# A change to a kernel

A Trainium2 kernel in raw Bass. Each change is traced through the code before it is run; then its result is given, and at the end why.

## The inputs

From the reference program:

~~~python
kernel_name = 'mk_dlrm_tower_d1_rec_r8_8e6c21'
~~~

The reference program's inputs, by name, type and shape:

~~~text
r_dense_features: float32 [2048, 128]
ids: int32 [2048, 26]
tbl_0: float32 [12500, 128]
tbl_1: float32 [1250, 128]
tbl_2: float32 [12500, 128]
tbl_3: float32 [125000, 128]
tbl_4: float32 [12500, 128]
tbl_5: float32 [12500, 128]
tbl_6: float32 [1000, 128]
tbl_7: float32 [1250, 128]
tbl_8: float32 [1250, 128]
tbl_9: float32 [1000, 128]
tbl_10: float32 [1250, 128]
tbl_11: float32 [12500, 128]
tbl_12: float32 [1250, 128]
tbl_13: float32 [12500, 128]
tbl_14: float32 [12500, 128]
tbl_15: float32 [1000, 128]
tbl_16: float32 [1000, 128]
tbl_17: float32 [1000, 128]
tbl_18: float32 [1000, 128]
tbl_19: float32 [12500, 128]
tbl_20: float32 [1000, 128]
tbl_21: float32 [1250, 128]
tbl_22: float32 [1000, 128]
tbl_23: float32 [1250, 128]
tbl_24: float32 [1250, 128]
tbl_25: float32 [1000, 128]
W_top1: float32 [607, 512]
b_top1: float32 [512]
W_top2: float32 [512, 256]
b_top2: float32 [256]
W_top3: float32 [256, 1]
~~~

## The kernel

This version passes the check below.

~~~python
from collections import namedtuple
from contextlib import ExitStack
import concourse.bass as bass
from concourse import mybir
F32 = mybir.dt.float32
F32R = mybir.dt.float32r
I32 = mybir.dt.int32
ALU = mybir.AluOpType
ACT = mybir.ActivationFunctionType
P = 128
LOOKED_UP = (6, 9, 15, 16, 17, 18, 20, 22, 25)
GATHERED = tuple(f for f in range(26) if f not in LOOKED_UP)
FEATURES = 1 + len(GATHERED) + len(LOOKED_UP)
ROWS = 1 + len(GATHERED)
LOOKUPS = len(LOOKED_UP)
PAIRS = FEATURES * (FEATURES - 1) // 2
LATER = FEATURES - 1
BANK = 512
TILES = 4
SIZES = (2, 4, 4, 4, 2)
CHUNK = TILES * P
GROUP = 4
GROUPS = P // GROUP
TALL = GROUP * FEATURES
QUAD = 32
ACROSS = (GROUP - 1) * QUAD + QUAD - 4
TURN = BANK // P
TURNS = -(-ROWS // TURN)
UNIT = 8
UNITS = GROUPS // UNIT
COLS_TURNS = -(-LATER // TURN)
K_PAIRS = 3
PK = PAIRS // K_PAIRS
K1 = 1 + K_PAIRS
K_ROWS = 8
HOTS = LOOKUPS * K_ROWS
H1_SLOTS = 2
HOT_SLOTS = 4
ID_SLOTS = 2
ID_BANKS = 1
FIRST_TILES = (0, 1, TILES)
RING_ROWS = 44
RING_TILES = 3
LATE = 6
LATE_BLOCKS = {("columns", 6): 4, ("pairs", 2): 4, **{("layer1", n): 4 for n in range(4)}}
BLOCKS = {
    2: {("unit", 0, 1): 6, ("unit", 0, 2): 6, ("unit", 0, 3): 6, ("unit", 1, 0): 7, ("unit", 1, 1): 7,
        ("unit", 1, 2): 8, ("unit", 1, 3): 8, **LATE_BLOCKS},
    4: {("unit", 0, 1): 2, ("unit", 0, 2): 3, ("unit", 0, 3): 3, **{("unit", 1, u): 4 for u in range(UNITS)},
        **{("unit", t, u): 3 for t in (2, 3) for u in range(UNITS)}, **LATE_BLOCKS},
}
assert all(sum(blocks.values()) == HOTS and sum(n for step, n in blocks.items() if step[0] == "unit") == LATE * K_ROWS
           for blocks in BLOCKS.values())
LAYER2_AFTER = ((), (0,), (), (1, 2))
DMA = 16
SPREAD = 112
Chunk = namedtuple("Chunk", "n first tiles")
CHUNKS = [Chunk(n, sum(SIZES[:n]), tiles) for n, tiles in enumerate(SIZES)]
def width(chunk):
    return chunk.tiles * P
def groups_in(chunk):
    return chunk.tiles * GROUPS
def steps_of(tiles):
    return ([("unit", t, u) for t in range(tiles) for u in range(UNITS)] + [("columns", g) for g in range(COLS_TURNS)]
            + [("pairs", k) for k in range(K_PAIRS)] + [("layer1", n) for n in range(4)])
def offset(row):
    return row * FEATURES - row * (row + 1) // 2
def turn_range(g):
    return g * TURN, min((g + 1) * TURN, ROWS)
def turns_before(u, awaited):
    if awaited and u >= UNITS - 1:
        return range(TURNS - 1, TURNS - 1 + (u == UNITS))
    return range(-(-u * TURNS // UNITS), min(-(-(u + 1) * TURNS // UNITS), TURNS))
def turns_until(row):
    return row // ROWS * TURNS + row % ROWS // TURN + 1
def blocks_before(chunk, step):
    steps = steps_of(chunk.tiles)
    return sum(BLOCKS[chunk.tiles].get(before, 0) for before in steps[:steps.index(step)])
def blocks_after(chunk, *step):
    first = blocks_before(chunk, step)
    return range(first, first + BLOCKS[chunk.tiles].get(step, 0))
def hots_after(chunk, *step):
    blocks = blocks_after(chunk, *step)
    first = 0 if step == ("unit", 0, 0) else min(blocks.start + HOT_SLOTS, HOTS)
    return range(first, min(blocks.stop + HOT_SLOTS, HOTS))
def dlrm_tower(nc, dense, ids, ids_t, tables, w1, b1, w2, b2, w3, out):
    B, D = dense.shape
    H1, H2 = w1.shape[1], w2.shape[1]
    N1, N2 = H1 // P, H2 // P
    tiles = sum(SIZES)
    RK = tables[LOOKED_UP[0]].shape[0] // K_ROWS
    assert D == P and PK * K_PAIRS == PAIRS and B == tiles * P
    assert all(tables[f].shape[0] == RK * K_ROWS for f in LOOKED_UP) and K_ROWS % HOT_SLOTS == 0
    first_pair, dense_again = D, D + PAIRS
    COLS_STEPS = (-(-COLS_TURNS // 2), COLS_TURNS // 2)
    with ExitStack() as ctx:
        def sb(name, shape, dt=F32):
            return ctx.enter_context(nc.sbuf_tensor(name, shape, dt))
        def sem(name):
            return ctx.enter_context(nc.semaphore(name))
        ident = sb("ident", [P, P])
        w1_hi = sb("w1_hi", [P, K1, H1], F32R)
        w1_lo = sb("w1_lo", [P, K1, H1], F32R)
        w2_hi = sb("w2_hi", [P, N1, H2], F32R)
        w2_lo = sb("w2_lo", [P, N1, H2], F32R)
        w3_sb = sb("w3_sb", [P, N2])
        b1_sb = sb("b1_sb", [P, N1])
        b2_sb = sb("b2_sb", [P, N2])
        table_hi = sb("table_hi", [RK, LOOKUPS, K_ROWS, D], F32R)
        table_lo = sb("table_lo", [RK, LOOKUPS, K_ROWS, D], F32R)
        row_number_int = sb("row_number_int", [RK, K_ROWS], I32)
        row_number_sb = sb("row_number_sb", [RK, K_ROWS])
        index = sb("index", [P, tiles, 26], I32)
        rows = sb("rows", [P, RING_ROWS, D])
        turned = sb("turned", [P, 2, GROUPS, TALL])
        table_ids = sb("table_ids", [P, ID_SLOTS, CHUNK], I32)
        one_hot = sb("one_hot", [RK, HOT_SLOTS, CHUNK], F32R)
        looked_up = sb("looked_up", [P, LOOKUPS, CHUNK])
        input_hi = sb("input_hi", [P, K1, CHUNK], F32R)
        input_lo = sb("input_lo", [P, K1, CHUNK], F32R)
        y = sb("y", [P, tiles])
        gram = sb("gram", [P, TILES * GROUPS, LATER])
        h1_hi = sb("h1_hi", [P, H1_SLOTS, CHUNK], F32R)
        h1_lo = sb("h1_lo", [P, H1_SLOTS, CHUNK], F32R)
        pairs = turned[:, (TILES - 1) % 2].rearrange("p i f -> p (i f)")[:, 0:GROUP * PAIRS].rearrange("p (q f) -> p q f", q=GROUP)
        raw = [room[0:RK, n * K_ROWS * D:(n + 1) * K_ROWS * D]
               for room in (looked_up[:, 0:LOOKUPS - 2].rearrange("p s b -> p (s b)"), turned[:].rearrange("p a i f -> p (a i f)"))
               for n in range(room.shape[1] // (K_ROWS * D))][0:LOOKUPS]
        late_room = gram[:].rearrange("p a f -> p (a f)")
        h2 = late_room[:, 0:N2 * CHUNK].rearrange("p (n b) -> p n b", n=N2)
        last_y = late_room[0:1, N2 * CHUNK:(N2 + 1) * CHUNK]
        w1_raw = late_room[:, 0:K1 * H1].rearrange("p (k n) -> p k n", k=K1)
        w2_raw = late_room[:, K1 * H1:K1 * H1 + N1 * H2]
        w1_again = looked_up[:, LOOKUPS - 3, :]
        id_rows = table_ids[0:26, 0, 0:SIZES[0] * P]
        id_values = table_ids[0:26, 1, 0:SIZES[0] * P].bitcast(F32)
        turn_bank = [ctx.enter_context(nc.psum_tensor(f"turn_bank{i}", [P, TURN, P], F32)) for i in range(2)]
        gram_bank = [ctx.enter_context(nc.psum_tensor(f"gram_bank{i}", [P, BANK], F32)) for i in range(2)]
        spare_bank = ctx.enter_context(nc.psum_tensor("spare_bank", [P, BANK], F32))
        row_number = ctx.enter_context(nc.psum_tensor("row_number", [P, BANK], F32))
        late_bank = [ctx.enter_context(nc.psum_tensor(f"late_bank{i}", [P, BANK], F32)) for i in range(2)]
        ident_made = sem("ident_made")
        numbers_made = sem("numbers_made")
        numbers_ready = sem("numbers_ready")
        weights_loaded = sem("weights_loaded")
        table_loaded = [sem(f"table_loaded{s}") for s in range(LOOKUPS)]
        table_rest_loaded = [sem(f"table_rest_loaded{s}") for s in range(LOOKUPS)]
        hi_made = sem("hi_made")
        hi_shown = sem("hi_shown")
        lo_made = sem("lo_made")
        w1_merged = sem("w1_merged")
        w1_hi_made = sem("w1_hi_made")
        w1_lo_made = sem("w1_lo_made")
        w2_hi_made = sem("w2_hi_made")
        w2_lo_made = sem("w2_lo_made")
        index_loaded = [sem(f"index_loaded{i}") for i in range(len(FIRST_TILES))]
        id_rows_loaded = sem("id_rows_loaded")
        id_values_made = sem("id_values_made")
        ids_spread = sem("ids_spread")
        ids_copied = sem("ids_copied")
        dense_loaded = [sem(f"dense_loaded{i}") for i in range(RING_TILES)]
        ids_loaded = [sem(f"ids_loaded{s}") for s in range(LOOKUPS)]
        gathered = [[sem(f"gathered{i}_{g}") for g in range(TURNS)] for i in range(RING_TILES)]
        one_hot_made = sem("one_hot_made")
        one_hot_used = sem("one_hot_used")
        found_copied = sem("found_copied")
        first_placed = sem("first_placed")
        found_placed = sem("found_placed")
        rows_turned = sem("rows_turned")
        rows_copied = [sem(f"rows_copied{i}") for i in range(2)]
        gram_done = sem("gram_done")
        gram_copied = [sem(f"gram_copied{i}") for i in range(2)]
        cols_turned = sem("cols_turned")
        cols_copied = [sem(f"cols_copied{i}") for i in range(2)]
        pairs_turned = sem("pairs_turned")
        pairs_hi_made = sem("pairs_hi_made")
        pairs_split = sem("pairs_split")
        dense_hi_made = sem("dense_hi_made")
        dense_split = sem("dense_split")
        h1_summed = sem("h1_summed")
        h1_made = sem("h1_made")
        h1_hi_made = sem("h1_hi_made")
        h1_split = sem("h1_split")
        h1_used = sem("h1_used")
        h2_summed = sem("h2_summed")
        h2_made = sem("h2_made")
        y_summed = sem("y_summed")
        y_copied = sem("y_copied")
        stored = sem("stored")
        w1_rows = w1[first_pair:first_pair + PAIRS, :].rearrange("(k p) n -> p k n", p=PK)
        weight_loads = [
            (w1_raw[:, 0, :], w1[0:D, :]),
            (w1_raw[0:PK, 1:K1, :], w1_rows),
            (w1_again, w1[dense_again:dense_again + D, :]),
            (w2_raw.rearrange("p (k n) -> p k n", k=N1), w2.rearrange("(k p) n -> p k n", p=P)),
            (w3_sb[:], w3),
            (b1_sb[:], b1),
            (b2_sb[:], b2),
        ]
        index_tiles = ids.rearrange("(n p) f -> p n f", p=P)
        dense_tiles = dense.rearrange("(n p) d -> n p d", p=P)
        free_bank = [bank[:] for bank in (*gram_bank, spare_bank)]
        whole_turn_bank = [turn_bank[i][:].rearrange("p f b -> p (f b)") for i in range(2)]
        cols_bank = [*whole_turn_bank, *free_bank, whole_turn_bank[0], free_bank[0]]
        pairs_bank = free_bank
        h1_bank = [late_bank[n % 2][:] for n in range(N1)]
        h2_bank = [free_bank[2], free_bank[0]]
        y_bank = late_bank[0][:, 0:TILES]
        last_y_bank = late_bank[0][0:1, :]
        assert len(cols_bank) == COLS_TURNS and len(h2_bank) == N2 and len(LAYER2_AFTER) == N1
        def copy_products(engine, chunk, n):
            mine = int(engine is nc.scalar)
            copy = nc.scalar.copy if mine else nc.vector.tensor_copy
            engine.wait_ge(gram_done, chunk.first * UNITS + n + 1)
            of = gram_bank[mine][0:ACROSS, 0:UNIT * LATER].rearrange("p (k f) -> p k f", k=UNIT)
            copy(gram[0:ACROSS, n * UNIT:(n + 1) * UNIT, :], of).then_inc(gram_copied[mine], 1)
        def copy_cols(engine, chunk, g):
            copy = nc.scalar.copy if g % 2 else nc.vector.tensor_copy
            high = groups_in(chunk)
            if g < 2:
                engine.wait_ge(dense_split, TILES + chunk.first + chunk.tiles)
            engine.wait_ge(cols_turned, chunk.n * COLS_TURNS + g + 1)
            for i in range(g * TURN, min((g + 1) * TURN, LATER)):
                of = cols_bank[g][0:high, i % TURN * P:(i % TURN + 1) * P].rearrange("p (q f) -> p q f", q=GROUP)
                last = copy(pairs[0:high, :, offset(i):offset(i + 1)], of[:, :, i + 1:FEATURES])
            last.then_inc(cols_copied[g % 2], 1)
        def copy_rows(engine, chunk, t, turns):
            copy = nc.scalar.copy if engine is nc.scalar else nc.vector.tensor_copy
            for g in turns:
                n = t * TURNS + g
                engine.wait_ge(dense_split, TILES + chunk.first + t - 1)
                engine.wait_ge(rows_turned, chunk.first * TURNS + n + 1)
                f0, f1 = turn_range(g)
                to = turned[:, t % 2].rearrange("p i (q f) -> p f q i", q=GROUP)
                of = turn_bank[n % 2][:, 0:f1 - f0, :].rearrange("p f (q i) -> p f q i", q=GROUP)
                copy(to[:, f0:f1], of).then_inc(rows_copied[n % 2], 1)
        def place_found(engine, chunk, t):
            copy, placed = (nc.scalar.copy, found_placed) if engine is nc.scalar else (nc.vector.tensor_copy, first_placed)
            engine.wait_ge(found_copied, (chunk.n + 2) * LOOKUPS)
            if t >= 2:
                engine.wait_ge(gram_done, (chunk.first + t - 1) * UNITS)
            to = turned[:, t % 2].rearrange("p i (q f) -> p f q i", q=GROUP)[:, ROWS:FEATURES]
            of = looked_up[:, :, t * P:(t + 1) * P].rearrange("p s (q i) -> p s q i", q=GROUP)
            copy(to, of).then_inc(placed, 1)
        def wait_all_rows(engine, turns):
            for i in range(2):
                if (turns + 1 - i) // 2 > 0:
                    engine.wait_ge(rows_copied[i], (turns + 1 - i) // 2)
        def id_bank(s):
            return spare_bank[0:RK, 0:width(CHUNKS[0])]
        def id_slot(s):
            return looked_up[0:RK, LOOKUPS - 2 + (s + 1) % 2, 0:width(CHUNKS[0])]
        def found_bank(chunk, s):
            if s >= LATE:
                bank = whole_turn_bank[(s + 1) % 2]
            elif chunk.n == 0:
                bank = late_bank[s % 2]
            else:
                bank = (spare_bank, *late_bank)[s % 3]
            return bank[:, 0:width(chunk)]
        def found_before(chunk, s):
            return s - (3 if chunk.n > 0 and s < LATE else 2)
        def height(k):
            return P if k == 0 else PK
        block = ctx.enter_context(nc.Block())
        @block.sync
        def _(sp):
            def load_dense(n):
                if n * ROWS >= RING_ROWS:
                    sp.wait_ge(rows_turned, turns_until(n * ROWS - RING_ROWS))
                sp.dma_start(rows[:, n * ROWS % RING_ROWS, :], dense_tiles[n]).then_inc(dense_loaded[n % RING_TILES], DMA)
            def load_ids(chunk, s):
                lookup = chunk.n * LOOKUPS + s
                sp.wait_ge(one_hot_made, max(lookup - ID_SLOTS + 1, LOOKUPS) * K_ROWS)
                sp.dma_start(table_ids[:, lookup % ID_SLOTS, 0:width(chunk)],
                             ids_t[LOOKED_UP[s], chunk.first * P:(chunk.first + chunk.tiles) * P].partition_broadcast(P)
                             ).then_inc(ids_loaded[s], DMA)
            def load_table(s):
                of = tables[LOOKED_UP[s]].rearrange("(p k) d -> p (k d)", k=K_ROWS)
                sp.dma_start(raw[s][0:SPREAD], of[0:SPREAD]).then_inc(table_loaded[s], DMA)
                sp.dma_start(raw[s][SPREAD:RK], of[SPREAD:RK]).then_inc(table_rest_loaded[s], DMA)
            def store(chunk):
                sp.wait_ge(y_copied, chunk.n + 2)
                sp.dma_start(out[chunk.first * P:(chunk.first + chunk.tiles) * P, :].rearrange("(t p) o -> p (t o)", p=P),
                             y[:, chunk.first:chunk.first + chunk.tiles], allow_slow_non_contiguous=True).then_inc(stored, DMA)
            def store_last(chunk):
                sp.wait_ge(y_copied, chunk.n + 2)
                sp.dma_start(out[chunk.first * P:(chunk.first + chunk.tiles) * P, :].rearrange("b n -> n b"),
                             last_y[:, 0:width(chunk)]).then_inc(stored, DMA)
            def load_index(i):
                first, end = [*FIRST_TILES, tiles][i:i + 2]
                sp.dma_start(index[:, first:end, :], index_tiles[:, first:end, :]).then_inc(index_loaded[i], DMA)
            load_index(0)
            sp.dma_start(id_rows, ids_t[:, 0:width(CHUNKS[0])]).then_inc(id_rows_loaded, DMA)
            load_table(0)
            load_dense(0)
            load_index(1)
            for s in range(1, LOOKUPS):
                load_table(s)
                if s == 4:
                    load_dense(1)
            for to, of in weight_loads:
                sp.dma_start(to, of).then_inc(weights_loaded, DMA)
            load_index(2)
            load_dense(2)
            for chunk in CHUNKS[:-1]:
                following, ahead = CHUNKS[chunk.n + 1], chunk.first + RING_TILES
                load_ids(following, 0)
                load_ids(following, 1)
                load_dense(ahead)
                if chunk.n > 0:
                    store(CHUNKS[chunk.n - 1])
                load_ids(following, 2)
                if chunk.tiles == 2:
                    load_ids(following, 3)
                    load_dense(ahead + 1)
                    load_ids(following, 4)
                    load_ids(following, 5)
                else:
                    load_dense(ahead + 1)
                    load_ids(following, 3)
                    load_ids(following, 4)
                    load_dense(ahead + 2)
                    load_ids(following, 5)
                    if ahead + 3 < tiles:
                        load_dense(ahead + 3)
                for s in range(LATE, LOOKUPS):
                    load_ids(following, s)
            store(CHUNKS[-2])
            store_last(CHUNKS[-1])
            sp.wait_ge(stored, len(CHUNKS) * DMA)
        @block.gpsimd
        def _(pool):
            pool.memset(ident[:], 0.0).then_inc(ident_made, 1)
            pool.iota(row_number_int[:], pattern=[[1, K_ROWS]], base=0, channel_multiplier=K_ROWS).then_inc(numbers_made, 1)
            pool.wait_ge(ident_made, 1)
            pool.affine_select(out=ident[:], in_=ident[:], compare_op=ALU.not_equal, fill=1.0, base=0,
                               pattern=[[-1, P]], channel_multiplier=1).then_inc(ident_made, 1)
            for t in range(tiles):
                if t in FIRST_TILES:
                    pool.wait_ge(index_loaded[FIRST_TILES.index(t)], DMA)
                for n, f in enumerate(GATHERED):
                    row = t * ROWS + n + 1
                    if row >= RING_ROWS and (n == 0 or (row - RING_ROWS) % ROWS % TURN == 0):
                        pool.wait_ge(rows_turned, turns_until(row - RING_ROWS))
                    pool.indirect_dma_start(
                        out=rows[:, row % RING_ROWS, :], out_offset=None, in_=tables[f],
                        in_offset=bass.IndirectOffsetOnAxis(ap=index[:, t, f:f + 1], axis=0),
                    ).then_inc(gathered[t % RING_TILES][(n + 1) // TURN], DMA)
        @block.tensor
        def _(pe):
            def look_up(chunk, blocks):
                for n in blocks:
                    s, k = divmod(n, K_ROWS)
                    if k == 0 and s >= LATE:
                        wait_all_rows(pe, chunk.first * TURNS)
                    if k == 0 and found_before(chunk, s) >= 0:
                        pe.wait_ge(found_copied, (chunk.n + 1) * LOOKUPS + found_before(chunk, s) + 1)
                    if k == 0 and s == 1:
                        pe.wait_ge(y_copied, max(chunk.n, 1))
                    pe.wait_ge(one_hot_made, chunk.n * HOTS + n + 1)
                    hot = one_hot[:, n % HOT_SLOTS, 0:width(chunk)]
                    bank = found_bank(chunk, s)
                    pe.matmul(bank, table_hi[:, s, k, :], hot, start=k == 0, stop=False)
                    pe.matmul(bank, table_lo[:, s, k, :], hot, start=False, stop=k == K_ROWS - 1).then_inc(one_hot_used, 1)
            def turn_rows(chunk, t, turns):
                tile = chunk.first + t
                i, times = tile % RING_TILES, tile // RING_TILES + 1
                for g in turns:
                    n = t * TURNS + g
                    f0, f1 = turn_range(g)
                    if g == 0:
                        pe.wait_ge(dense_loaded[i], times * DMA)
                        pe.wait_ge(found_copied, (chunk.n + 2) * LOOKUPS)
                    pe.wait_ge(gathered[i][g], times * DMA * (f1 - f0 - (g == 0)))
                    if chunk.first * TURNS + n >= 2:
                        pe.wait_ge(rows_copied[n % 2], (chunk.first * TURNS + n) // 2)
                    for f in range(f0, f1):
                        last = pe.transpose(turn_bank[n % 2][:, f - f0, :], rows[:, (tile * ROWS + f) % RING_ROWS, :], ident[:])
                    last.then_inc(rows_turned, 1)
            def products(chunk, t, u):
                if u == 0:
                    wait_all_rows(pe, (chunk.first + t + 1) * TURNS)
                    if t == 0:
                        pe.wait_ge(first_placed, chunk.n + 1)
                    else:
                        pe.wait_ge(found_placed, chunk.first - chunk.n + t)
                n = t * UNITS + u
                pe.wait_ge(gram_copied[n % 2], UNITS + (chunk.first * UNITS + n) // 2)
                for k in range(UNIT):
                    for q in range(GROUP):
                        sample = turned[:, t % 2, u * UNIT + k, q * FEATURES:(q + 1) * FEATURES]
                        last = pe.matmul(gram_bank[n % 2][q * QUAD:q * QUAD + FEATURES, k * LATER:(k + 1) * LATER],
                                         sample, sample[:, 0:LATER], start=True, stop=True)
                last.then_inc(gram_done, 1)
            def turn_products(chunk, g, more):
                high = groups_in(chunk)
                if g == 0:
                    for i in range(2):
                        pe.wait_ge(gram_copied[i], UNITS + (chunk.first + chunk.tiles) * UNITS // 2)
                if more and cols_bank[g] is free_bank[2]:
                    pe.wait_ge(found_copied, (chunk.n + 2) * LOOKUPS + LATE - 2)
                if g >= COLS_TURNS - 2:
                    pe.wait_ge(cols_copied[0], chunk.n * COLS_STEPS[0] + g - (COLS_TURNS - 2) + 1)
                for i in range(g * TURN, min((g + 1) * TURN, LATER)):
                    last = pe.transpose(cols_bank[g][0:high, i % TURN * P:i % TURN * P + ACROSS], gram[0:ACROSS, 0:high, i],
                                        ident[0:ACROSS, 0:ACROSS])
                last.then_inc(cols_turned, 1)
            def turn_pairs(chunk, k):
                high = groups_in(chunk)
                if k == 0:
                    for i in range(2):
                        pe.wait_ge(cols_copied[i], (chunk.n + 1) * COLS_STEPS[i])
                to = pairs_bank[k][0:PK, 0:width(chunk)].rearrange("p (t q i) -> p q t i", q=GROUP, i=GROUPS)
                for q in range(GROUP):
                    last = pe.transpose(to[:, q], pairs[0:high, q, k * PK:(k + 1) * PK], ident[0:high, 0:high])
                last.then_inc(pairs_turned, 1)
            def add_layer1(chunk, n, k):
                p, cols, wide = height(k), slice(n * P, (n + 1) * P), width(chunk)
                for w, x in ((w1_hi, input_hi), (w1_hi, input_lo), (w1_lo, input_hi)):
                    last = pe.matmul(h1_bank[n][:, 0:wide], w[0:p, k, cols], x[0:p, k, 0:wide],
                                     start=k == 0 and x is input_hi and w is w1_hi, stop=k == K1 - 1 and w is w1_lo)
                return last
            def dense_ahead(chunk, n, more):
                if n == 0:
                    pe.wait_ge(dense_split, TILES + chunk.first + chunk.tiles)
                    pe.wait_ge(y_copied, chunk.n + 1)
                if more:
                    pe.wait_ge(found_copied, (chunk.n + 2) * LOOKUPS + LATE - 1 + n)
                add_layer1(chunk, n, 0)
            def layer1(chunk, n):
                if n >= 2:
                    pe.wait_ge(h1_split, chunk.n * N1 + n - 1)
                for k in range(int(n < 2), K1):
                    if n == 0:
                        pe.wait_ge(pairs_split, chunk.n * K_PAIRS + k)
                    last = add_layer1(chunk, n, k)
                last.then_inc(h1_summed, 1)
            def layer2(chunk, k):
                wide = width(chunk)
                pe.wait_ge(h1_split, chunk.n * N1 + k + 1)
                for n in range(N2):
                    for w, x in ((w2_hi, h1_hi), (w2_hi, h1_lo), (w2_lo, h1_hi)):
                        last = pe.matmul(h2_bank[n][:, 0:wide], w[:, k, n * P:(n + 1) * P], x[:, k % H1_SLOTS, 0:wide],
                                         start=k == 0 and x is h1_hi and w is w2_hi, stop=k == N1 - 1 and w is w2_lo)
                    if k == N1 - 1:
                        last.then_inc(h2_summed, 1)
                    elif n == N2 - 1:
                        last.then_inc(h1_used, 1)
            def layer3(chunk):
                pe.wait_ge(h2_made, (chunk.n + 2) * N2)
                for t in range(chunk.tiles):
                    for k in range(N2):
                        last = pe.matmul(y_bank[:, t:t + 1], h2[:, k, t * P:(t + 1) * P], w3_sb[:, k:k + 1],
                                         start=k == 0, stop=k == N2 - 1)
                last.then_inc(y_summed, 1)
            def last_layer3(chunk):
                wide = width(chunk)
                for k in range(N2):
                    pe.wait_ge(h2_made, (chunk.n + 1) * N2 + k + 1)
                    last = pe.matmul(last_y_bank[:, 0:wide], w3_sb[:, k:k + 1], h2[:, k, 0:wide], start=k == 0, stop=k == N2 - 1)
                last.then_inc(y_summed, 1)
            def work_off(chunk, following):
                more = following is not None
                for t in range(chunk.tiles):
                    awaited = not more and t == chunk.tiles - 2
                    for u in range(UNITS):
                        if t + 1 < chunk.tiles:
                            turn_rows(chunk, t + 1, turns_before(u, awaited))
                        products(chunk, t, u)
                        if more:
                            look_up(following, blocks_after(chunk, "unit", t, u))
                    if awaited:
                        turn_rows(chunk, t + 1, turns_before(UNITS, awaited))
                dense_ahead(chunk, 0, more)
                for g in range(COLS_TURNS):
                    turn_products(chunk, g, more)
                    if more:
                        if g == COLS_TURNS - 1:
                            pe.wait_ge(cols_copied[1], chunk.n * COLS_STEPS[1] + 1)
                        look_up(following, blocks_after(chunk, "columns", g))
                for k in range(K_PAIRS):
                    turn_pairs(chunk, k)
                    if more:
                        look_up(following, blocks_after(chunk, "pairs", k))
                dense_ahead(chunk, 1, more)
                for n in range(N1):
                    layer1(chunk, n)
                    if more:
                        look_up(following, blocks_after(chunk, "layer1", n))
                    for k in LAYER2_AFTER[n]:
                        layer2(chunk, k)
                if more:
                    turn_rows(following, 0, range(0, 2))
                layer2(chunk, N1 - 1)
                if more:
                    turn_rows(following, 0, range(2, TURNS))
                    layer3(chunk)
                else:
                    last_layer3(chunk)
            def spread_ids(s):
                if s == 0:
                    pe.wait_ge(ident_made, 2)
                    pe.wait_ge(id_values_made, 1)
                if s >= ID_BANKS:
                    pe.wait_ge(ids_copied, s - ID_BANKS + 1)
                f = LOOKED_UP[s]
                pe.matmul(id_bank(s), ident[0:26, f:f + 1].broadcast_to([26, RK]), id_values,
                          start=True, stop=True).then_inc(ids_spread, 1)
            spread_ids(0)
            spread_ids(1)
            for s in range(LOOKUPS):
                pe.wait_ge(lo_made, s + 1)
                pe.wait_ge(hi_made, s + 1)
                look_up(CHUNKS[0], range(s * K_ROWS, (s + 1) * K_ROWS))
                if s + 2 < LOOKUPS:
                    spread_ids(s + 2)
            pe.wait_ge(ids_copied, LOOKUPS)
            turn_rows(CHUNKS[0], 0, range(TURNS))
            pe.wait_ge(weights_loaded, len(weight_loads) * DMA)
            pe.wait_ge(w1_lo_made, K1)
            pe.wait_ge(w2_lo_made, 1)
            for chunk in CHUNKS[:-1]:
                work_off(chunk, CHUNKS[chunk.n + 1])
            work_off(CHUNKS[-1], None)
        @block.scalar
        def _(act):
            def copy_found(chunk, blocks):
                for n in blocks:
                    s = n // K_ROWS
                    if n == K_ROWS - 1 and chunk.n > 0:
                        act.wait_ge(first_placed, chunk.n)
                        act.wait_ge(found_placed, chunk.first - chunk.n)
                    if n % K_ROWS == K_ROWS - 1:
                        act.wait_ge(one_hot_used, (chunk.n + 1) * HOTS + n + 1)
                        bank = found_bank(chunk, s)
                        nc.scalar.copy(looked_up[:, s, 0:width(chunk)], bank).then_inc(found_copied, 1)
            def copy_pairs(chunk, k):
                wide = width(chunk)
                act.wait_ge(pairs_turned, chunk.n * K_PAIRS + k + 1)
                nc.scalar.copy(input_hi[0:PK, 1 + k, 0:wide], pairs_bank[k][0:PK, 0:wide]).then_inc(pairs_hi_made, 1)
            def relu1(chunk, n):
                wide = width(chunk)
                if n >= H1_SLOTS:
                    act.wait_ge(h1_used, chunk.n * (N1 - 1) + n - H1_SLOTS + 1)
                act.wait_ge(h1_summed, chunk.n * N1 + n + 1)
                for to, made in ((h1_hi[:, n % H1_SLOTS, 0:wide], h1_hi_made), (h1_bank[n][:, 0:wide], h1_made)):
                    nc.scalar.activation(to, h1_bank[n][:, 0:wide], ACT.Relu, bias=b1_sb[:, n:n + 1]).then_inc(made, 1)
            def relu2(chunk, n):
                wide = width(chunk)
                act.wait_ge(h2_summed, chunk.n * N2 + n + 1)
                nc.scalar.activation(h2[:, n, 0:wide], h2_bank[n][:, 0:wide], ACT.Relu,
                                     bias=b2_sb[:, n:n + 1]).then_inc(h2_made, 1)
            def copy_output(chunk, last):
                act.wait_ge(y_summed, chunk.n + 1)
                if last:
                    nc.scalar.copy(last_y[:, 0:width(chunk)], last_y_bank[:, 0:width(chunk)]).then_inc(y_copied, 1)
                else:
                    nc.scalar.copy(y[:, chunk.first:chunk.first + chunk.tiles], y_bank[:, 0:chunk.tiles]).then_inc(y_copied, 1)
            def work_off(chunk, following):
                more = following is not None
                for t in range(chunk.tiles):
                    awaited = not more and t == chunk.tiles - 2
                    for u in range(UNITS):
                        if u == 0 and t == chunk.tiles - 2:
                            place_found(act, chunk, chunk.tiles - 1)
                            if more:
                                copy_found(following, range(blocks_before(chunk, ("unit", t, 0))))
                        if t + 1 < chunk.tiles:
                            copy_rows(act, chunk, t + 1, turns_before(u, awaited))
                        if u % 2:
                            copy_products(act, chunk, t * UNITS + u)
                        if u == 1 and t < chunk.tiles - 2:
                            place_found(act, chunk, t + 1)
                        if more and t >= chunk.tiles - 2:
                            copy_found(following, blocks_after(chunk, "unit", t, u))
                    if awaited:
                        copy_rows(act, chunk, t + 1, turns_before(UNITS, awaited))
                for g in range(COLS_TURNS):
                    if g % 2:
                        copy_cols(act, chunk, g)
                    if more:
                        copy_found(following, blocks_after(chunk, "columns", g))
                for k in range(K_PAIRS):
                    copy_pairs(chunk, k)
                    if more:
                        copy_found(following, blocks_after(chunk, "pairs", k))
                for n in range(N1):
                    relu1(chunk, n)
                    if more:
                        copy_found(following, blocks_after(chunk, "layer1", n))
                if more:
                    copy_rows(act, following, 0, (0,))
                for n in range(N2):
                    relu2(chunk, n)
                if more:
                    copy_rows(act, following, 0, (2, 4))
                copy_output(chunk, not more)
            act.sem_inc(found_copied, LOOKUPS)
            act.sem_inc(gram_copied[1], UNITS)
            act.sem_inc(h2_made, N2)
            act.sem_inc(y_copied, 1)
            def round_table(s):
                act.wait_ge(table_loaded[s], DMA)
                act.wait_ge(table_rest_loaded[s], DMA)
                if s > 0:
                    act.wait_ge(lo_made, s)
                for half in range(2):
                    nc.scalar.copy(gram_bank[half][0:RK, :].bitcast(F32R), raw[s][:, half * BANK:(half + 1) * BANK]).then_inc(hi_shown, 1)
                nc.scalar.copy(table_hi[:, s].rearrange("p k d -> p (k d)"), raw[s]).then_inc(hi_made, 1)
            def copy_ids(s):
                if s >= 2:
                    act.wait_ge(one_hot_made, (s - 1) * K_ROWS)
                act.wait_ge(ids_spread, s + 1)
                nc.scalar.copy(id_slot(s), id_bank(s)).then_inc(ids_copied, 1)
            round_table(0)
            copy_ids(0)
            copy_ids(1)
            round_table(1)
            round_table(2)
            for s in range(2, LOOKUPS):
                copy_ids(s)
                if s - 2 == LOOKUPS - 3:
                    act.wait_ge(w1_merged, 1)
                copy_found(CHUNKS[0], range((s - 2) * K_ROWS, (s - 1) * K_ROWS))
                if s + 1 < LOOKUPS:
                    round_table(s + 1)
            nc.scalar.copy(w2_hi[:].rearrange("p k n -> p (k n)"), w2_raw).then_inc(w2_hi_made, 1)
            for k in range(K1):
                nc.scalar.copy(w1_hi[0:height(k), k], w1_raw[0:height(k), k]).then_inc(w1_hi_made, 1)
            copy_found(CHUNKS[0], range((LOOKUPS - 2) * K_ROWS, HOTS))
            act.wait_ge(lo_made, LOOKUPS)
            copy_rows(act, CHUNKS[0], 0, (0, 2, 4))
            act.wait_ge(w2_lo_made, 1)
            act.wait_ge(w1_lo_made, K1)
            for chunk in CHUNKS[:-1]:
                work_off(chunk, CHUNKS[chunk.n + 1])
            work_off(CHUNKS[-1], None)
        @block.vector
        def _(dve):
            def one_hots(chunk, blocks):
                wide = width(chunk)
                for n in blocks:
                    s, k = divmod(n, K_ROWS)
                    if k == 0:
                        if chunk.n == 0:
                            dve.wait_ge(ids_copied, s + 1)
                        else:
                            dve.wait_ge(ids_loaded[s], chunk.n * DMA)
                    dve.wait_ge(one_hot_used, (chunk.n + 1) * HOTS + n - HOT_SLOTS + 1)
                    hot = one_hot[:, n % HOT_SLOTS, 0:wide]
                    if chunk.n == 0:
                        last = nc.vector.tensor_scalar(hot, id_slot(s), row_number_sb[:, k:k + 1], None, ALU.is_equal)
                    else:
                        last = nc.vector.tensor_tensor(hot, table_ids[0:RK, (chunk.n * LOOKUPS + s) % ID_SLOTS, 0:wide],
                                                       row_number[0:RK, k:k + 1].broadcast_to([RK, wide]), ALU.is_equal)
                    last.then_inc(one_hot_made, 1)
            def copy(to, of):
                return nc.vector.tensor_tensor(to, of, of, ALU.max)
            def split_dense(chunk, t):
                samples = slice(t * P, (t + 1) * P)
                dense_t = turned[:, t % 2].rearrange("p i (q f) -> p f q i", q=GROUP)[:, 0]
                hi, lo = (part[:, 0, samples].rearrange("p (q i) -> p q i", q=GROUP) for part in (input_hi, input_lo))
                copy(hi, dense_t).then_inc(dense_hi_made, 1)
                dve.wait_ge(dense_hi_made, chunk.first + t + 1)
                nc.vector.tensor_tensor(lo, dense_t, hi.bitcast(F32), ALU.subtract).then_inc(dense_split, 1)
            def split_pairs(chunk, k):
                wide = width(chunk)
                dve.wait_ge(pairs_hi_made, chunk.n * K_PAIRS + k + 1)
                nc.vector.tensor_tensor(input_lo[0:PK, 1 + k, 0:wide], pairs_bank[k][0:PK, 0:wide],
                                        input_hi[0:PK, 1 + k, 0:wide].bitcast(F32), ALU.subtract).then_inc(pairs_split, 1)
            def split_h1(chunk, n):
                wide = width(chunk)
                dve.wait_ge(h1_hi_made, chunk.n * N1 + n + 1)
                dve.wait_ge(h1_made, chunk.n * N1 + n + 1)
                nc.vector.tensor_tensor(h1_lo[:, n % H1_SLOTS, 0:wide], h1_bank[n][:, 0:wide],
                                        h1_hi[:, n % H1_SLOTS, 0:wide].bitcast(F32), ALU.subtract).then_inc(h1_split, 1)
            def work_off(chunk, following):
                more = following is not None
                for t in range(chunk.tiles):
                    for u in range(UNITS):
                        if u % 2 == 0:
                            copy_products(dve, chunk, t * UNITS + u)
                        if u + 1 == UNITS:
                            split_dense(chunk, t)
                        if more:
                            one_hots(following, hots_after(chunk, "unit", t, u))
                for g in range(COLS_TURNS):
                    if g % 2 == 0:
                        copy_cols(dve, chunk, g)
                    if more:
                        one_hots(following, hots_after(chunk, "columns", g))
                for k in range(K_PAIRS):
                    split_pairs(chunk, k)
                    if more:
                        one_hots(following, hots_after(chunk, "pairs", k))
                for n in range(N1):
                    if more:
                        one_hots(following, hots_after(chunk, "layer1", n))
                    split_h1(chunk, n)
                if more:
                    place_found(dve, following, 0)
                    copy_rows(dve, following, 0, (1, 3))
            dve.sem_inc(gram_copied[0], UNITS)
            dve.sem_inc(one_hot_used, HOTS)
            dve.sem_inc(dense_split, TILES)
            dve.wait_ge(id_rows_loaded, DMA)
            nc.vector.tensor_copy(id_values, id_rows).then_inc(id_values_made, 1)
            dve.wait_ge(numbers_made, 1)
            nc.vector.tensor_copy(row_number[0:RK, 0:K_ROWS], row_number_int[:]).then_inc(numbers_ready, 1)
            nc.vector.tensor_copy(row_number_sb[:], row_number_int[:]).then_inc(numbers_ready, 1)
            dve.wait_ge(numbers_ready, 2)
            one_hots(CHUNKS[0], range(HOT_SLOTS))
            for s in range(LOOKUPS):
                low = table_lo[:, s].rearrange("p k d -> p (k d)")
                for half in range(2):
                    cols = slice(half * BANK, (half + 1) * BANK)
                    dve.wait_ge(hi_shown, 2 * s + half + 1)
                    last = nc.vector.tensor_tensor(low[:, cols], raw[s][:, cols], gram_bank[half][0:RK, :], ALU.subtract)
                last.then_inc(lo_made, 1)
                one_hots(CHUNKS[0], range(max(HOT_SLOTS, s * K_ROWS), (s + 1) * K_ROWS))
                if s == LOOKUPS - 2:
                    dve.wait_ge(weights_loaded, len(weight_loads) * DMA)
                    nc.vector.tensor_tensor(w1_raw[:, 0], w1_raw[:, 0], w1_again, ALU.add).then_inc(w1_merged, 1)
            dve.wait_ge(w2_hi_made, 1)
            nc.vector.tensor_tensor(w2_lo[:].rearrange("p k n -> p (k n)"), w2_raw,
                                    w2_hi[:].rearrange("p k n -> p (k n)").bitcast(F32), ALU.subtract).then_inc(w2_lo_made, 1)
            for k in range(K1):
                dve.wait_ge(w1_hi_made, k + 1)
                nc.vector.tensor_tensor(w1_lo[0:height(k), k], w1_raw[0:height(k), k],
                                        w1_hi[0:height(k), k].bitcast(F32), ALU.subtract).then_inc(w1_lo_made, 1)
            dve.wait_ge(w1_lo_made, K1)
            dve.wait_ge(lo_made, LOOKUPS)
            place_found(dve, CHUNKS[0], 0)
            copy_rows(dve, CHUNKS[0], 0, (1, 3))
            for chunk in CHUNKS[:-1]:
                work_off(chunk, CHUNKS[chunk.n + 1])
            work_off(CHUNKS[-1], None)
_TABLES = [f"tbl_{i}" for i in range(26)]
_INS = ["r_dense_features", "ids", *_TABLES, "W_top1", "b_top1", "W_top2", "b_top2", "W_top3"]
_BY_PARTITION = ("b_top1", "b_top2", "W_top3")
def _rows_by_slot(d):
    at = {}
    for a in range(FEATURES):
        for b in range(a + 1, FEATURES):
            at[a, b] = d + len(at)
    table = [0] + [1 + f for f in GATHERED + LOOKED_UP]
    order = [at[tuple(sorted((table[a], table[b])))] for a in range(FEATURES) for b in range(a + 1, FEATURES)]
    return list(range(d)) + order + list(range(d + PAIRS, d + PAIRS + d))
def kernel(**inputs):
    import numpy as _np
    import concourse.bacc as _bacc
    from concourse import mybir as _mybir
    from concourse.bass_utils import run_bass_kernel_spmd as _run
    nc = _bacc.Bacc("TRN2", target_bir_lowering=False, num_devices=1, dynamic_dma_scratch_size=8192)
    given = {name: _np.asarray(inputs[name]) for name in _INS}
    for name in _BY_PARTITION:
        given[name] = given[name].reshape(-1, P).T
    given["W_top1"] = given["W_top1"][_rows_by_slot(given["r_dense_features"].shape[1])]
    given["ids_by_table"] = given["ids"].T
    arrays, args = {}, {}
    for name, a in given.items():
        a = _np.ascontiguousarray(a)
        arrays[f"in_{name}_dram"] = a
        args[name] = nc.dram_tensor(f"in_{name}_dram", a.shape, _mybir.dt.from_np(a.dtype), kind="ExternalInput").ap()
    shape = (given["r_dense_features"].shape[0], 1)
    out = nc.dram_tensor("out_0_dram", shape, F32, kind="ExternalOutput").ap()
    dlrm_tower(nc, args["r_dense_features"], args["ids"], args["ids_by_table"], [args[n] for n in _TABLES],
               args["W_top1"], args["b_top1"], args["W_top2"], args["b_top2"], args["W_top3"], out)
    r = _run(nc, [arrays], core_ids=[0])
    return r.results[0]["out_0_dram"]
~~~

## The check

Each version is built for the chip and then run in the instruction-level simulator with its race detector on. The run must end, and the outputs must be finite and agree with the reference within bounds. A version can fail by a data race, a semaphore race, a deadlock, NaN or inf, wrong values, a read of memory that it has not written, or a refusal by the build. The simulator fills memory that was never written with NaN and refuses most reads of bytes that still belong to an earlier tile. The race detector takes semaphore waits and drains, with what follows from them, as order. Queue order serves between TensorE's matmuls and transposes, except in the row-tile case below; on another engine it does not order a compute instruction's write after an earlier compute instruction's read, whatever the distance. It also counts as data races, when nothing orders them, two engines on one PSUM bank and 32-partition quadrant, reads included; two matmuls from different row tiles of one tiling mode into one bank and quadrant; and two Pool instructions in which different Q7 cores both read or both write the same 16 partitions, the cores being counted from each operand's start partition. A wait on an engine's compute instruction covers its earlier compute instructions. Most reads of SBUF or PSUM bytes last written under another tensor's name are refused, padding included.

## Change 1, to the kernel above

~~~diff
--- before.py
+++ after.py
@@ -17,7 +17,7 @@
 LATER = FEATURES - 1
 BANK = 512
 TILES = 4
-SIZES = (2, 4, 4, 4, 2)
+SIZES = (4, 4, 4, 4)
 CHUNK = TILES * P
 GROUP = 4
 GROUPS = P // GROUP
@@ -266,6 +266,8 @@
         @block.sync
         def _(sp):
             def load_dense(n):
+                if n >= tiles:
+                    return
                 if n * ROWS >= RING_ROWS:
                     sp.wait_ge(rows_turned, turns_until(n * ROWS - RING_ROWS))
                 sp.dma_start(rows[:, n * ROWS % RING_ROWS, :], dense_tiles[n]).then_inc(dense_loaded[n % RING_TILES], DMA)
@@ -322,10 +324,11 @@
                     load_ids(following, 4)
                     load_dense(ahead + 2)
                     load_ids(following, 5)
-                    if ahead + 3 < tiles:
-                        load_dense(ahead + 3)
+                    load_dense(ahead + 3)
                 for s in range(LATE, LOOKUPS):
                     load_ids(following, s)
+            for n in range(CHUNKS[-1].first + RING_TILES, tiles):
+                load_dense(n)
             store(CHUNKS[-2])
             store_last(CHUNKS[-1])
             sp.wait_ge(stored, len(CHUNKS) * DMA)
~~~

### Trace

1. Hunk 1: `SIZES` goes from (2,4,4,4,2) to (4,4,4,4). It alters `CHUNKS`, `width(CHUNKS[0])`, `BLOCKS` choice, and every count built on `chunk.n` or `chunk.first`. Hunk 2: `load_dense` returns for n >= tiles. Hunk 3: the four-tile branch always calls `load_dense(ahead + 3)`. The added loop after the chunk loop loads `CHUNKS[-1].first + RING_TILES` up to tiles; semaphores `dense_loaded`, `rows_turned`.

2. Shapes. Tiles stay 16, so `B == tiles * P`, `index` and `y` keep their sizes. Firsts are 0, 4, 8, 12. ROWS=18, TURNS=5, FEATURES=27, LATER=26, UNITS=4, COLS_TURNS=7. `BLOCKS[4]` has 48 unit blocks plus 24 late ones, 72 = HOTS. SBUF does not grow.

3. Does a 512-wide chunk 0 fit its borrowed rooms? `id_rows` and `id_values` fill one 512-column slot of `table_ids` each. `id_bank` is 512 fp32, one bank. `id_slot` uses `looked_up` slots 7 and 8. Found slot s overwrites raw[s//2] for s<6 after `one_hot_used`, which follows `lo_made` s+1; slot 6 waits for `w1_merged`; slots 7 and 8 are overwritten only after their own eight hots are used. The first `load_ids` waits for 72 hots, after every spread.

4. Dense loads. Before the loop: 0, 1, 2. Chunk 0 gives 3,4,5,6; chunk 1 gives 7..10; chunk 2 gives 11..14; the new loop gives range(15,16). Each tile is loaded once, and the new return never fires.

5. Can SP deadlock in chunk 0? Hots for chunk 1 total 4,6,9,12 after tile 0, then 16,20,24,28, then 31,34,37,40. `load_ids(1,2)` needs 80, so 8 hots, at unit (0,2). Dense 4 needs `rows_turned` 8, tile 1 turn 2, at (0,1). `load_ids` 3, 4 and 5 need 16, 24 and 32 hots, reached at (1,0), (1,2) and (2,1). Dense 6 needs turns_until(64)=18, tile 3 turn 2, at (2,1). No hot needs an id row queued behind its own wait.

6. Dense 15: 270-44=226, turns_until = 60+2+1 = 63. Turn 2 of tile 12 comes at the end of chunk 2 in `turn_rows(following, 0, range(2, TURNS))`. Ahead of it on SP, `load_ids(3,8)` waits for 34*8=272, the hots of chunk 3 through s=6, made in chunk 2. The PE needs tile 15 only at t=2 of chunk 3. The wait for 63 also follows the PE's wait on tile 12's `dense_loaded[0]`, so the counts do not mix.

7. The last chunk has four tiles, `awaited` at t=2. Turns per u are 0-1, 2, 3, none, then 4, on both PE and ACT. Turn n=15 is global 75, bank 1, waiting for `rows_copied[1]` 37, the number of earlier odd turns. ACT's `place_found` for t=3 waits for `gram_done` 56, the products of tile 13. PE's t=2 wait on `found_placed` is 12-3+2=11, and ACT has placed 9+2. At t=3 it is 12, placed before the copies.

8. Banks in the last chunk: high=128, columns reach 3*128+124=508. g=5 and g=6 wait for `cols_copied[0]` 13 and 14, covering g=0 and g=2. `late_bank[0]` is taken by `dense_ahead` after `y_copied` 4 = initial 1 plus chunks 0..2. `h2` takes 1024 of 3328 gram columns and `last_y` 1024:1536; `last_y_bank` is 512 fp32 on one partition.

9. Does chunk 1's lookup during chunk 0 meet stale bank use? s=0 takes `spare_bank`, after `ids_copied` 9. s=1 takes `late_bank[0]`, with `y_copied` 1 trivial, but `turn_rows` already waited for `found_copied` 18. s>=6 waits for ten copies on each turn bank. Chunk 0's first placements into `turned` follow `lo_made` 9 on both engines. ACT's reuse of `looked_up` waits for `first_placed` 1 and `found_placed` 3, exactly the placements made.

10. Stores: chunks 0 and 1 inside the loop, 2 and 3 after it, total 64 = the final wait. `FIRST_TILES` still covers tiles 0, 1-3, 4-15. Turn parity holds, since each chunk has 20 turns.

11. Nothing found fails. The riskiest new access is dense tile 15's late load into the ring; `sp.wait_ge(rows_turned, 63)` closes both reuse and semaphore order. The forecast is a pass.

Verdict before the run: it passes the check (chance of passing: 90 in 100).

### Result

The version passed the check. It also gave the right result on a Trainium2 chip.

## Why change 1 passed

A near version deadlocked:

~~~text
DeadlockException: Deadlock detected!
simulate(): machine quiescent with 14 timeline(s) still parked — deadlock:
  Core 0: PE is stuck at I-4793 (EventSemaphore, just before kernel.py:379): dense_loaded0 (Sem137) is 80 and must be >= 96. Everything found on this core that adds to it has run; SP I-149 (DMACopy, kernel.py:271) is the last in program order.
  Core 0: DVE is stuck at I-6788 (TensorCopy, kernel.py:216): gram_done (Sem172) is 56 and must be >= 57. PE I-4840 (Matmult, kernel.py:393) would add 1, but comes 44 instructions 
~~~

From that version to this one:

~~~diff
--- before.py
+++ after.py
@@ -267,4 +267,6 @@
         def _(sp):
             def load_dense(n):
+                if n >= tiles:
+                    return
                 if n * ROWS >= RING_ROWS:
                     sp.wait_ge(rows_turned, turns_until(n * ROWS - RING_ROWS))
@@ -323,8 +325,9 @@
                     load_dense(ahead + 2)
                     load_ids(following, 5)
-                    if ahead + 3 < tiles:
-                        load_dense(ahead + 3)
+                    load_dense(ahead + 3)
                 for s in range(LATE, LOOKUPS):
                     load_ids(following, s)
+            for n in range(CHUNKS[-1].first + RING_TILES, tiles):
+                load_dense(n)
             store(CHUNKS[-2])
             store_last(CHUNKS[-1])
~~~

The delicate place is the dense load of the last tile. With `SIZES = (4, 4, 4, 4)`, the chunk loop on SP loads tiles 3 to 6, 7 to 10 and 11 to 14 after the first three, so tile 15 is left over. The added `for n in range(CHUNKS[-1].first + RING_TILES, tiles)` is `range(15, 16)` and loads it.

The near version had no such loop. Tile 15 maps to `dense_loaded[0]`, and `turn_rows` waits for (15 // 3 + 1) * 16 = 96. Tiles 0, 3, 6, 9 and 12 give only 80, which are the two values in the message. PE parks there before the products of tile 14. `gram_done` therefore stays at 14 * 4 = 56, and DVE waits for 57.

In the original sizes the last chunk starts at 14, so loads through tile 15 were already issued by the loop over earlier chunks.

The added load cannot block itself. Its `rows_turned` wait is for `turns_until(226)` = 63, which is turn 2 of tile 12. PE issues that turn at the end of chunk 2, before it needs tile 15. The same wait protects the ring slot being overwritten. The deciding rule comes from the code: every dense tile that PE awaits needs one increment of 16.

The trace in hindsight. The forecast was right. Steps 4 and 6 decided it: step 4 counted the loads up to `range(15,16)`, and step 6 showed that the wait for 63 is met before PE needs tile 15. Steps 7 and 8 covered the four-tile last chunk, and steps 3 and 9 the 512-wide first one. The pass agrees with the wait counts and bank use traced there, and the near run confirms that PE stops at 80 of 96 when the load is missing. No step rested on left-out lines.

To carry over. When chunk sizes change in a kernel whose loads run a fixed number of tiles ahead, list every tile loaded across all chunks and compare it with every tile awaited; then check that any added tail load's own wait is met before its consumer blocks.
